# A change to a kernel

A Trainium2 kernel in raw Bass. Each change is traced through the code before it is run; then its result is given, and at the end why.

## The inputs

From the reference program:

~~~python
kernel_name = 'mk_adaln_d1_jaxref_r8_5ae1de'
~~~

The reference program's inputs, by name, type and shape:

~~~text
L0_attn_input_tensor: float32 [4, 1024, 128]
L0_attn_attention_mask: int32 [8, 512]
L0_attn_Wq: float32 [128, 128]
L0_attn_bq: float32 [128]
L0_attn_Wk: float32 [128, 128]
L0_attn_bk: float32 [128]
L0_attn_Wv: float32 [128, 128]
L0_attn_bv: float32 [128]
L0_attn_Wd: float32 [128, 128]
L0_attn_bd: float32 [128]
L0_attn_gamma: float32 [128]
L0_attn_beta: float32 [128]
L0_ffn_W_exp: float32 [128, 512]
L0_ffn_b_exp: float32 [512]
L0_ffn_up_weights: float32 [9, 256, 2, 2]
L0_ffn_up_bias: float32 [512]
L0_ffn_down_weights: float32 [9, 256, 2, 2]
L0_ffn_W_con: float32 [512, 128]
L0_ffn_b_con: float32 [128]
L0_ffn_down_bias: float32 [128]
L0_c: float32 [4, 128]
L0_wmod: float32 [128, 768]
~~~

## The kernel

This version passes the check below. Parts that the changes do not touch are left out, as marked.

~~~python
from contextlib import ExitStack
import concourse.bass as bass
from concourse import mybir
ALU = mybir.AluOpType
ACT = mybir.ActivationFunctionType
AX_X = mybir.AxisListType.X
AX_XY = mybir.AxisListType.XY
F32 = mybir.dt.float32
BF16 = mybir.dt.bfloat16
P = 128
TILES = 4
LN_EPS = 1e-5
ATTN_LN_EPS = 1e-12
ATTN_EPS = 1e-6
GATE_FLOOR = 0.25
def adaln_block_kernel(nc, x_in, Wq, bq, Wk, bk, Wv, bv, Wd, bd, gamma, beta, W_exp, b_exp, up_w, up_bias,
                       down_w, W_con, b_con, down_bias, c_in, wmod, out):
    B, S, D = x_in.shape
    HID = W_exp.shape[1]
    CH = HID // P
    NS = up_w.shape[0]
    HEADS, HD = 16, D // 16
    GROUPS = B * S // (TILES * P)
    PER_B = GROUPS // B
    assert D == P and PER_B == 2 and CH == 4 and NS == 9 and GROUPS == 8
    SMALL = NS - 2
    x_v = x_in.rearrange("b (p j) d -> p b j d", p=P)
    out_v = out.rearrange("b (p j) d -> p b j d", p=P)
    with ExitStack() as ctx:
        def sb(name, shape, dt=F32):
            return ctx.enter_context(nc.sbuf_tensor(name, shape, dt))
        def sem(name):
            return ctx.enter_context(nc.semaphore(name))
        bank = [ctx.enter_context(nc.psum_tensor(f"bank{i}", [P, 512], F32)) for i in range(8)]
# ... lines 35 to 55 left out
        w_raw = sb("w_raw", [P, 4, P])
        wT = sb("wT", [P, 4, P])
        wmod_s = sb("wmod_s", [P, 6 * D])
        bias_1 = sb("bias_1", [P, 2 + B])
        bias_h = sb("bias_h", [P, 2, 2 + B], BF16)
# ... lines 61 to 63 left out
        fb_row = sb("fb_row", [P, 2])
        bv_row = sb("bv_row", [1, D])
        vb_row = sb("vb_row", [1, B, D])
        sh3 = sb("sh3", [3, B, D], BF16)
        gamma_rep = sb("gamma_rep", [P, D])
        beta_rep = sb("beta_rep", [P, D])
        sig = sb("sig", [P, 3, B])
        sc = sb("sc", [P, B])
        sc_rep = sb("sc_rep", [P, B, P])
        modc = sb("modc", [P, 6, B])
        gbw = sb("gbw", [P, 3, B])
        gbc = sb("gbc", [P, 2, B])
        bsum = sb("bsum", [P, 1])
        scale_rep = sb("scale_rep", [P, B, D])
        ga_rep = sb("ga_rep", [P, B, D])
        ga_sign = sb("ga_sign", [P, B, D])
# ... lines 80 to 133 left out
        reps_in = sem("reps_in")
        bv_in = sem("bv_in")
        x_ld = [sem(f"x_ld{g}") for g in range(GROUPS)]
        raw_in = [sem(f"raw_in{i}") for i in range(2)]
# ... lines 138 to 153 left out
        sc_ready = sem("sc_ready")
        sc_rep_ready = sem("sc_rep_ready")
        modT_ready = sem("modT_ready")
        modc_step = sem("modc_step")
        modc_ready = sem("modc_ready")
        mod_rep = sem("mod_rep")
        rep_copied = sem("rep_copied")
        ga_copied = sem("ga_copied")
        gate_step = sem("gate_step")
        gate_ready = sem("gate_ready")
        gate_b = sem("gate_b")
        bias_step = sem("bias_step")
        bias_ready = sem("bias_ready")
        vb_mm = sem("vb_mm")
        vb_ready = sem("vb_ready")
        sh_mm = sem("sh_mm")
        sh_ready = sem("sh_ready")
        gates_mm = sem("gates_mm")
        fsel_step = sem("fsel_step")
        prod_step = [sem(f"prod_step{i}") for i in range(2)]
# ... lines 174 to 184 left out
        relu_ready = sem("relu_ready")
        exp_ready = sem("exp_ready")
        phi_ready = sem("phi_ready")
        sums_done = sem("sums_done")
        g_saved = sem("g_saved")
        gT_mm = sem("gT_mm")
        gT_saved = sem("gT_saved")
# ... lines 192 to 244 left out
        def tiles(buf, g, w=D):
            return buf[:, bass.ds(g * TILES, TILES), 0:w]
        def used(eng, s, value):
            if not isinstance(value, int) or value > 0:
                eng.wait_ge(s, value)
        def apart(eng):
            eng.nop(nofuse=True)
        def bc(ap, shape):
            return ap.to_broadcast(shape)
        def per_tile(rep, b):
            return bc(rep[:, bass.ds(b, 1), :], [P, TILES, D])
        def region(t):
            return (8 * t, 8) if t < 2 else (4 * 2 ** t, 4 * 2 ** t)
        def products(eng, i, stages):
            def part(t):
                n = 2 ** (t + 1)
                if t == NS - 1:
                    return t_mat[:, i, :, :].rearrange("p c n -> p (c n)")
                return prod[:, i, 4 * n - 8:8 * n - 8]
            for t in stages:
                if t == 0:
                    w = raw[:, i, 0:8].rearrange("p (k o i) -> p k i o", k=2, o=2)
                    for k in range(2):
                        ins = eng.tensor_copy(part(0).rearrange("p (k i o) -> p k i o", k=2, i=2)[:, k], w[:, k])
                    ins.then_inc(prod_step[i], 1)
                elif t == 1:
                    eng.wait_ge(prod_step[i], 1)
                    w = raw[:, i, 8:16].rearrange("p (l o i) -> p i o l", o=2, i=2)
                    for h in range(2):
                        ins = eng.tensor_tensor(
                            part(1).rearrange("p (h c o l) -> p h c o l", h=2, c=2, o=2)[:, h],
                            bc(part(0).rearrange("p (h c l) -> p h c l", h=2, c=2)[:, h].unsqueeze(2), [P, 2, 2, 2]),
                            bc(w[:, h].unsqueeze(1), [P, 2, 2, 2]), ALU.mult)
                    ins.then_inc(prod_step[i], 1)
                else:
                    if t == 2:
                        eng.wait_ge(fsel_step, 2 * i + 2)
                    eng.wait_ge(prod_step[i], t)
                    eng.tensor_tensor(part(t).rearrange("p (c o l) -> p c o l", c=CH, o=2),
                                      bc(part(t - 1).rearrange("p (c l) -> p c l", c=CH).unsqueeze(2), [P, CH, 2, 2 ** t]),
                                      bc(fsel[:, i, 2 ** (t + 1):2 ** (t + 2)].rearrange("p (o l) -> p o l", o=2)
                                         .unsqueeze(1), [P, CH, 2, 2 ** t]),
                                      ALU.mult).then_inc(t_ready[i] if t == NS - 1 else prod_step[i], 1)
        block = ctx.enter_context(nc.Block())
        @block.sync
        def _(sp):
# ... lines 291 to 294 left out
            sp.dma_start(rows[3:7, :], up_bias.rearrange("(a d) -> a d", d=P)).then_inc(rows_in, 16)
            sp.dma_start(bv_row[:, :], bv.rearrange("(a d) -> a d", a=1)).then_inc(bv_in, 16)
            for g in range(2, GROUPS):
                h = g % 2 * 4
# ... lines 299 to 317 left out
            def store(b, k):
                g = 2 * b + k
                sp.wait_ge(out_ready, g + 1)
                sp.dma_start(out_v[:, bass.ds(b, 1), 4 * k:4 * k + 4, :].squeeze(1),
                             tiles(x, g)).then_inc(stored, 16)
            with sp.Fori(0, B) as b:
                store(b, 0)
                store(b, 1)
            sp.wait_ge(stored, 16 * GROUPS)
        @block.gpsimd
        def _(pool):
            pool.memset(ident[:, :], 0.0).then_inc(id_zero, 1)
            pool.wait_ge(id_zero, 1)
            pool.affine_select(out=ident[:, :], in_=ident[:, :], compare_op=ALU.not_equal, fill=1.0, base=0,
                               pattern=[[-1, P]], channel_multiplier=1).then_inc(id_ready, 1)
            pool.memset(power[:, :], -0.5).then_inc(power_ready, 1)
            pool.memset(eps1[:, :], LN_EPS).then_inc(power_ready, 1)
            pool.memset(eps23[:, 0:4], ATTN_LN_EPS).then_inc(power_ready, 1)
            pool.memset(eps23[:, 4:8], LN_EPS).then_inc(power_ready, 1)
            pool.memset(ones[:, :], 1.0).then_inc(const_ready, 1)
            pool.memset(ones_bf[:, :], 1.0).then_inc(const_ready, 1)
            pool.memset(r[:, :, D:D + 1], 1.0).then_inc(const_ready, 1)
            def ln1(b):
                s = slice(8 * b, 8 * b + 8)
                pool.wait_ge(ln1_stats, 2 * b + 2)
                pool.tensor_tensor(ve1[:, s], mv1[:, s, 1], eps1[:, :], ALU.add).then_inc(ln1_pool, 1)
                pool.tensor_scalar(nm1[:, s], mv1[:, s, 0], -1.0, None, ALU.mult).then_inc(ln1_pool, 1)
                pool.wait_ge(ln1_pool, 3 * b + 2)
                pool.tensor_tensor(rs1[:, s], ve1[:, s], power[:, :], ALU.pow).then_inc(ln1_pool, 1)
                pool.wait_ge(ln1_pool, 3 * b + 3)
                pool.tensor_tensor(nb1[:, s], nm1[:, s], rs1[:, s], ALU.mult).then_inc(ln1_scale, 1)
            pool.wait_ge(power_ready, 4)
            ln1(0)
            pool.memset(head_mask[:, :], 1.0).then_inc(mask_step, 1)
            hm = head_mask[:, :].rearrange("p (h e) -> p h e", e=HD)
            pool.wait_ge(mask_step, 1)
            pool.affine_select(out=hm, in_=hm, compare_op=ALU.is_ge, fill=0.0, base=0,
                               pattern=[[-HD, HEADS], [0, HD]], channel_multiplier=1).then_inc(mask_step, 1)
            pool.wait_ge(mask_step, 2)
            pool.affine_select(out=hm, in_=hm, compare_op=ALU.is_ge, fill=0.0, base=HD - 1,
                               pattern=[[HD, HEADS], [0, HD]], channel_multiplier=-1).then_inc(mask_step, 1)
            ln1(1)
            pool.wait_ge(rep_copied, 1)
            def scale_r(b, k):
                g = 2 * b + k
                pool.wait_ge(n1a_ready, g + 1)
                pool.wait_ge(n1v_ready, g + 1)
                apart(pool)
                pool.tensor_tensor(tiles(r, g), n1[:, k, :, :], per_tile(scale_rep, b), ALU.mult).then_inc(r_ready, 1)
            scale_r(0, 0)
            scale_r(0, 1)
            ln1(2)
            scale_r(1, 0)
            scale_r(1, 1)
            ln1(3)
            with pool.Fori(2, B) as b:
                scale_r(b, 0)
                scale_r(b, 1)
            pool.wait_ge(raw_in[1], 16 * (NS - 1))
            products(pool, 1, range(NS))
            def divisor(b, k):
                g = 2 * b + k
                used(pool, den_ready, g)
                apart(pool)
                pool.tensor_tensor(qk[:, :, :], tiles(q, g), per_tile(ks_rep, b), ALU.mult).then_inc(qks_ready, 1)
            def step_b(b, k, attn=True, prev=True, more=True):
                g = 2 * b + k
                if prev:
                    bp = b - 1 + k
                    pool.wait_ge(nh_ready, g)
                    apart(pool)
                    pool.tensor_tensor(nh[:, 1 - k, :, :], nh[:, 1 - k, :, :], per_tile(gg_rep, bp),
                                       ALU.mult).then_inc(nhg_ready, 1)
                if more:
                    if k == 0:
                        divisor(b, 1)
                    else:
                        divisor(b + 1, 0)
                if attn:
                    pool.tensor_tensor(tiles(x, g), tiles(x, g), per_tile(gbeta_rep, b), ALU.add).then_inc(xb_ready, 1)
                lo, hi = (0 if attn else 4), (8 if prev else 4)
                if attn:
                    pool.wait_ge(ln2_stats, g + 1)
                if prev:
                    pool.wait_ge(ln3_stats, g)
                    used(pool, n3a_ready, g - 1)
                    used(pool, n3v_ready, g - 1)
                used(pool, nh_ready, g - 1)
                pool.tensor_tensor(ve[:, lo:hi], mv[:, k, lo:hi, 1], eps23[:, lo:hi], ALU.add).then_inc(ln_pool, 1)
                pool.tensor_scalar(nm[:, lo:hi], mv[:, k, lo:hi, 0], -1.0, None, ALU.mult).then_inc(ln_pool, 1)
                pool.wait_ge(ln_pool, 3 * g + 2)
                pool.tensor_tensor(rs[:, k, lo:hi], ve[:, lo:hi], power[:, lo:hi], ALU.pow).then_inc(ln_pool, 1)
# ... lines 410 to 421 left out
            def gate_w_down(b):
                apart(pool)
                pool.tensor_tensor(w_down_g[:, bass.ds(b, 1), :, :].squeeze(1), w_down[:, :, :],
                                   bc(gb_rep[:, bass.ds(b, 1), :], [P, CH, D]), ALU.mult).then_inc(wdg_ready, 1)
            step_b(1, 0)
            pool.wait_ge(wdg_ready, 1)
# ... lines 428 to 438 left out
        def _(sc_e):
            sc_e.dma_start(c4[:, :], c_in).then_inc(c_ld, 16)
            sc_e.dma_start(wmod_s[:, :], wmod).then_inc(wmod_in, 16)
            sc_e.preload_act_table(ACT.Exp)
            sc_e.wait_ge(cT_ready, 1)
# ... lines 444 to 446 left out
            sc_e.wait_ge(wT_ready, 1)
            sc_e.copy(wT[:, :, :], bank[1][:, :].rearrange("p (a b) -> p a b", a=4)).then_inc(wT_copied, 1)
            def norm1(b, k):
                g = 2 * b + k
                sc_e.wait_ge(ln1_scale, b + 1)
                used(sc_e, n1T_ready, g - 1)
                used(sc_e, r_ready, g - 1)
                apart(sc_e)
                for t in range(2):
                    s = g * TILES + t
                    ins = sc_e.activation(n1[:, k, t, :], x[:, bass.ds(s, 1), :].squeeze(1), ACT.Identity,
                                          bias=nb1[:, bass.ds(s, 1)], scale=rs1[:, bass.ds(s, 1)])
                ins.then_inc(n1a_ready, 1)
            def shift_scale(b, k):
                g = 2 * b + k
                sc_e.wait_ge(n1T_ready, g + 1)
                used(sc_e, qk_ready, 2 * (g - 1))
                apart(sc_e)
                sc_e.activation(hT[:, k, :], bank[k][:, :], ACT.Identity, bias=modc[:, 0, bass.ds(b, 1)],
                                scale=modc[:, 1, bass.ds(b, 1)]).then_inc(hT_ready, 1)
            def exps(b, k):
                g = 2 * b + k
                for h in range(2):
                    sc_e.wait_ge(qk_ready, 2 * g + h + 1)
                    used(sc_e, phi_ready, 2 * (g - 1) + h + 1)
                    sc_e.activation(ev[:, h, :], bank[2 + 2 * k + h][:, :], ACT.Relu, bias=1.0,
                                    scale=-1.0).then_inc(relu_ready, 1)
                for h in range(2):
                    sc_e.wait_ge(relu_ready, 2 * g + h + 1)
                    sc_e.activation(e[:, h, :], ev[:, h, :], ACT.Exp, scale=-1.0).then_inc(exp_ready, 1)
            def step_a(b, k, norm=True):
                g = 2 * b + k
                shift_scale(b, k)
                if norm:
                    norm1(b + 1, k)
                if not isinstance(b, int) or g > 0:
                    exps(b - 1 + k, 1 - k)
            norm1(0, 0)
            norm1(0, 1)
            sc_e.wait_ge(modc_ready, 1)
            shift_scale(0, 0)
            shift_scale(0, 1)
            exps(0, 0)
            norm1(1, 0)
            sc_e.wait_ge(gates_mm, 1)
            sc_e.copy(ga_rep[:, :, :], bank[7][:, :].rearrange("p (a b) -> p a b", a=B)).then_inc(ga_copied, 1)
            norm1(1, 1)
            with sc_e.Fori(1, B - 1) as b:
# ... lines 495 to 502 left out
            def save_t_down(ic):
                sc_e.wait_ge(td_mm, ic + 1)
                sc_e.copy(t_down[:, ic, :].rearrange("q (p c) -> q c p", c=CH),
                          bank[7 - ic % 2][:, :].rearrange("q (c p) -> q c p", c=CH)).then_inc(td_saved, 1)
# ... lines 507 to 514 left out
            def attn_T(b, k):
                g = 2 * b + k
                sc_e.wait_ge(qnT_mm, g + 1)
                used(sc_e, attn_mm, g - 1)
                sc_e.copy(qT[:, k, :], bank[0][:, :]).then_inc(qT_ready, 1)
            def norm2(b, k):
                g = 2 * b + k
                sc_e.wait_ge(ln_scale, g + 1)
                used(sc_e, x1_ready, g - 1)
                for t in range(TILES):
                    ins = sc_e.activation(nh[:, k, t, :], hs[:, k, t, :], ACT.Identity,
                                          bias=nb[:, k, t:t + 1], scale=rs[:, k, t:t + 1])
                ins.then_inc(nh_ready, 1)
            def ffn_in_T(b, k):
                g = 2 * b + k
                sc_e.wait_ge(n3T_mm, g + 1)
                used(sc_e, up_mm, CH * (g - 1))
                apart(sc_e)
                sc_e.activation(h3T[:, k, :], bank[2][:, :], ACT.Identity, bias=modc[:, 3, bass.ds(b, 1)],
                                scale=modc[:, 4, bass.ds(b, 1)]).then_inc(h3T_ready, 1)
            def gelu(b, k, c):
                g = 2 * b + k
                sc_e.wait_ge(up_mm, CH * g + c + 1)
                if c == 0:
                    used(sc_e, down_mm, g - 1)
                sc_e.activation(act[:, k, c, :], bank[3 + c % 3][:, :], ACT.Gelu,
                                bias=b_up[:, c:c + 1]).then_inc(gelu_done, 1)
            def norm3(b, k):
                g = 2 * b + k
                sc_e.wait_ge(ln_scale, g + 1)
                used(sc_e, n3T_mm, g - 2)
                apart(sc_e)
                for t in range(2):
                    ins = sc_e.activation(n3[:, 1 - k, t, :], x[:, bass.ds(TILES * (g - 1) + t, 1), :].squeeze(1),
                                          ACT.Identity, bias=nb[:, k, 4 + t:5 + t], scale=rs[:, k, 4 + t:5 + t])
                ins.then_inc(n3a_ready, 1)
            def step_b(b, k, attn=True, ffn=True, norm=True, more=True):
                if ffn:
                    ffn_in_T(b - 1, k)
# ... lines 554 to 591 left out
        def _(dve):
            def stats1(g):
                dve.wait_ge(x_ld[g], 16)
                used(dve, ln1_stats, g - 1)
                for t in range(TILES):
                    ins = dve.bn_stats(bn1[:, g % 2, t, :], x[:, g * TILES + t, :])
                ins.then_inc(bn1_done, 1)
                dve.wait_ge(bn1_done, g + 1)
                for t in range(TILES):
                    ins = dve.bn_aggr(mv1[:, g * TILES + t, :], bn1[:, g % 2, t, :])
                ins.then_inc(ln1_stats, 1)
# ... lines 603 to 607 left out
            dve.wait_ge(bits_step, 1)
            dve.tensor_scalar(nbits[:, :], bits[:, :], -1.0, 1.0, ALU.mult, ALU.add).then_inc(bits_step, 1)
            stats1(0)
            dve.wait_ge(silu_exp, 1)
            dve.tensor_scalar(sig[:, 1, :], sig[:, 0, :], 1.0, None, ALU.add).then_inc(silu_step, 1)
            dve.wait_ge(silu_step, 1)
            dve.reciprocal(sig[:, 2, :], sig[:, 1, :]).then_inc(silu_step, 1)
            dve.wait_ge(silu_step, 2)
            dve.tensor_tensor(sc[:, :], bank[0][:, 0:B], sig[:, 2, :], ALU.mult).then_inc(sc_ready, 1)
            dve.wait_ge(sc_ready, 1)
            dve.tensor_copy(sc_rep[:, :, :], bc(sc[:, :].unsqueeze(2), [P, B, P])).then_inc(sc_rep_ready, 1)
            stats1(1)
            dve.wait_ge(modT_ready, 1)
            dve.tensor_copy(modc[:, :, :], bank[5][:, 0:24].rearrange("p (j b) -> p j b", j=6)).then_inc(modc_step, 1)
            dve.wait_ge(modc_step, 1)
            for j in (1, 4):
                ins = dve.tensor_scalar(modc[:, j, :], modc[:, j, :], 1.0, None, ALU.add)
            ins.then_inc(modc_ready, 1)
            dve.wait_ge(cols_ready, 1)
            dve.tensor_copy(cols[:, :], bank[3][:, 0:7]).then_inc(cols_copied, 1)
            dve.wait_ge(cols_copied, 1)
            dve.wait_ge(modc_step, 1)
            dve.tensor_scalar(bias_1[:, 0:2], cols[:, 0:2], 1.0, None, ALU.add)
            dve.tensor_scalar(bias_1[:, 2:], modc[:, 0, :], cols[:, 2:3], None, ALU.add).then_inc(bias_step, 1)
            dve.wait_ge(bias_step, 1)
            dve.tensor_copy(bias_h[:, 0, :], bias_1[:, :]).then_inc(bias_step, 1)
            dve.wait_ge(bias_step, 2)
            dve.tensor_copy(bias_p[:, :, 0], bias_h[:, 0, :])
            dve.tensor_tensor(bias_f[:, :], bias_1[:, :], bias_h[:, 0, :], ALU.subtract).then_inc(bias_step, 1)
            dve.wait_ge(bias_step, 3)
            dve.tensor_copy(bias_h[:, 1, :], bias_f[:, :]).then_inc(bias_step, 1)
            dve.wait_ge(bias_step, 4)
            dve.tensor_copy(bias_p[:, :, 1], bias_h[:, 1, :])
            dve.tensor_tensor(bias_p[:, :, 2], bias_f[:, :], bias_h[:, 1, :], ALU.subtract).then_inc(bias_step, 1)
            def norm1(b, k):
                g = 2 * b + k
                dve.wait_ge(ln1_scale, b + 1)
                used(dve, n1T_ready, g - 1)
                used(dve, r_ready, g - 1)
                apart(dve)
                for t in range(2, TILES):
                    s = g * TILES + t
                    ins = dve.tensor_scalar(n1[:, k, t, :], x[:, bass.ds(s, 1), :].squeeze(1),
                                            rs1[:, bass.ds(s, 1)], nb1[:, bass.ds(s, 1)], ALU.mult, ALU.add)
                ins.then_inc(n1v_ready, 1)
            norm1(0, 0)
            norm1(0, 1)
            stats1(2)
            stats1(3)
            dve.wait_ge(parts_mm, 1)
            dve.tensor_copy(bias3[:, :], bank[4][0:3, 0:2 * D]).then_inc(bias_ready, 1)
            def replicas(h):
                dve.wait_ge(mod_rep, h + 1)
                dve.wait_ge(bd_in, 16)
                for b in range(2 * h, 2 * h + 2):
                    m = bank[6 + h][:, b % 2 * 2 * D:][:, 0:2 * D]
                    dve.tensor_scalar(scale_rep[:, b, :], m[:, D:2 * D], 1.0, None, ALU.add).then_inc(rep_copied, 1)
                    dve.tensor_tensor(shift_rep[:, b, :], m[:, 0:D], bd_rep[:, :], ALU.add).then_inc(rep_copied, 1)
            dve.wait_ge(vb_mm, 1)
            dve.wait_ge(bv_in, 16)
            dve.tensor_tensor(vb_row[:, :, :], bank[2][0:1, :].rearrange("p (a b) -> p a b", a=B),
                              bc(bv_row[:, :].unsqueeze(1), [1, B, D]), ALU.add).then_inc(vb_ready, 1)
            dve.wait_ge(mod_rep, 1)
            dve.tensor_scalar(scale_rep[:, :, :], bank[6][:, :].rearrange("p (a b) -> p a b", a=B), 1.0, None,
                              ALU.add).then_inc(rep_copied, 1)
            dve.nop().then_inc(g_saved, 1)
            stats1(4)
            stats1(5)
            def weights(i, t, bit):
                at, n = region(t)
                return raw[:, bass.ds(i, 1), at:at + n].squeeze(1).rearrange("p (l o i) -> p i o l", o=2, i=2)[:, bit]
            def chosen(i, t):
                return fsel[:, bass.ds(i, 1), 2 ** (t + 1):2 ** (t + 2)].squeeze(1).rearrange("p (o l) -> p o l", o=2)
            def select_clear(i):
                for t in range(2, NS):
                    ins = dve.tensor_scalar(chosen(i, t), weights(i, t, 0), nbits[:, t - 2:t - 1], None, ALU.mult)
                ins.then_inc(fsel_step, 1)
            def select_set(i):
                dve.wait_ge(fsel_step, 2 * i + 1)
                apart(dve)
                for t in range(2, NS):
                    ins = dve.scalar_tensor_tensor(out=chosen(i, t), in0=weights(i, t, 1), scalar=bits[:, t - 2:t - 1],
                                                   in1=chosen(i, t), op0=ALU.mult, op1=ALU.add)
                ins.then_inc(fsel_step, 1)
            def phi(b, k):
                g = 2 * b + k
                dve.wait_ge(sums_done, g + 1)
                for h in range(2):
                    dve.wait_ge(exp_ready, 2 * g + h + 1)
                    em = e[:, h, :].rearrange("p (t w d) -> p t w d", t=2, w=2)
                    pv = bank[2 + 2 * k + h][:, :].rearrange("p (t w d) -> p t w d", t=2, w=2)
                    dve.tensor_tensor(kf[:, k, 2 * h:2 * h + 2, :], em[:, :, 1, :], pv[:, :, 1, :], ALU.max)
                    dve.tensor_tensor(q[:, bass.ds(TILES * g + 2 * h, 2), :], em[:, :, 0, :], pv[:, :, 0, :],
                                      ALU.max).then_inc(phi_ready, 1)
            def save_g(b):
                dve.wait_ge(sums_done, 2 * b + 4)
                dve.tensor_copy(gs[:, bass.ds(b, 1), :].squeeze(1), bank[6][:, 0:D + 1]).then_inc(g_saved, 1)
            def step_a(b, k, norm=True):
                g = 2 * b + k
                if norm:
                    norm1(b + 1, k)
                if not isinstance(b, int) or g > 0:
                    phi(b - 1 + k, 1 - k)
            norm1(1, 0)
            phi(0, 0)
            norm1(1, 1)
            stats1(6)
            stats1(7)
            for i in range(2):
                dve.wait_ge(raw_in[i], 16 * (NS - 1))
            with dve.Fori(1, B - 1) as b:
                step_a(b, 0)
                select_clear(b - 1)
                step_a(b, 1)
                select_set(b - 1)
                save_g(b - 1)
            step_a(B - 1, 0, norm=False)
            products(dve, 0, range(NS - 2))
            step_a(B - 1, 1, norm=False)
            save_g(B - 2)
            products(dve, 0, (NS - 2,))
            phi(B - 1, 1)
            save_g(B - 1)
            dve.wait_ge(g_saved, B + 1)
            dve.tensor_scalar(ks_eps[:, :], gs[:, :, D], ATTN_EPS, None, ALU.add).then_inc(ks_eps_ready, 1)
            dve.wait_ge(ks_eps_ready, 1)
            for b in range(B):
                ins = dve.tensor_scalar(ks_diag[:, b, :], ident[:, :], ks_eps[:, b:b + 1], None, ALU.mult)
            ins.then_inc(ks_diag_ready, 1)
            dve.wait_ge(ga_copied, 1)
            dve.tensor_scalar(ga_sign[:, :, :], ga_rep[:, :, :], 0.0, 2.0, ALU.is_ge, ALU.mult).then_inc(gate_step, 1)
            dve.scalar_tensor_tensor(out=ga_abs[:, :, :], in0=ga_rep[:, :, :], scalar=-1.0, in1=ga_rep[:, :, :],
                                     op0=ALU.mult, op1=ALU.max).then_inc(gate_step, 1)
            dve.wait_ge(gate_step, 2)
            dve.tensor_scalar(ga_abs[:, :, :], ga_abs[:, :, :], GATE_FLOOR, None, ALU.max).then_inc(gate_step, 1)
            dve.wait_ge(gate_step, 3)
            dve.scalar_tensor_tensor(out=ga_rep[:, :, :], in0=ga_sign[:, :, :], scalar=-1.0, in1=ga_abs[:, :, :],
                                     op0=ALU.add, op1=ALU.mult).then_inc(gate_ready, 1)
            dve.wait_ge(ks_mm, 1)
            dve.tensor_copy(ks_row[:, :, :], bank[3][0:1, :].rearrange("p (a b) -> p a b", a=B)).then_inc(ks_saved, 1)
            dve.wait_ge(ffn_in, 80)
            dve.tensor_tensor(bsum[:, :], fb_row[:, 0:1], fb_row[:, 1:2], ALU.add).then_inc(gate_b, 1)
            dve.tensor_scalar(gbw[:, 0, :], modc[:, 5, :], 0.0, 2.0, ALU.is_ge, ALU.mult).then_inc(gate_b, 1)
            dve.scalar_tensor_tensor(out=gbw[:, 1, :], in0=modc[:, 5, :], scalar=-1.0, in1=modc[:, 5, :],
                                     op0=ALU.mult, op1=ALU.max).then_inc(gate_b, 1)
            dve.wait_ge(gate_b, 3)
            dve.tensor_scalar(gbw[:, 2, :], gbw[:, 1, :], GATE_FLOOR, None, ALU.max).then_inc(gate_b, 1)
            dve.wait_ge(gate_b, 4)
            dve.scalar_tensor_tensor(out=gbc[:, 0, :], in0=gbw[:, 0, :], scalar=-1.0, in1=gbw[:, 2, :],
                                     op0=ALU.add, op1=ALU.mult).then_inc(gate_b, 1)
            dve.wait_ge(gate_b, 5)
            dve.tensor_scalar(gbc[:, 1, :], gbc[:, 0, :], bsum[:, 0:1], None, ALU.mult).then_inc(gate_b, 1)
            dve.wait_ge(kv_mm, 1)
            dve.wait_ge(mask_step, 3)
            dve.tensor_tensor(kvT[:, :, :], bank[5][:, :].rearrange("p (a b) -> p a b", a=B),
                              bc(head_mask[:, :].unsqueeze(1), [P, B, P]), ALU.mult).then_inc(kv_saved, 1)
            def divide(b, k):
                g = 2 * b + k
# ... lines 766 to 773 left out
                dve.tensor_tensor(qn[:, k, :, :].rearrange("p t (h e) -> p (t h) e", e=HD),
                                  tiles(q, g).rearrange("p t (h e) -> p (t h) e", e=HD),
                                  bc(z[:, :].unsqueeze(2), [P, TILES * HEADS, HD]), ALU.mult).then_inc(qn_ready, 1)
            def step_b(b, k, attn=True, prev=True, more=True, final=True, norm=True):
                g = 2 * b + k
                if attn:
# ... lines 780 to 782 left out
                    dve.tensor_tensor(hs[:, k, :, :], bank[1][:, :].rearrange("p (t d) -> p t d", t=TILES),
                                      tiles(r, g), ALU.add).then_inc(hs_ready, 1)
                    dve.wait_ge(hs_ready, g + 1)
                    used(dve, ln2_stats, g)
# ... lines 787 to 793 left out
                if prev:
                    dve.wait_ge(nhg_ready, g)
                    dve.wait_ge(xb_ready, g)
                    dve.tensor_tensor(tiles(x, g - 1), nh[:, 1 - k, :, :], tiles(x, g - 1), ALU.add).then_inc(x1_ready, 1)
                    dve.wait_ge(x1_ready, g)
                    used(dve, ln3_stats, g - 1)
# ... lines 800 to 811 left out
                if final:
                    dve.wait_ge(down_mm, g - 2)
                    dve.tensor_tensor(tiles(x, g - 3), bank[7 - k][:, :].rearrange("p (t d) -> p t d", t=TILES),
                                      tiles(x, g - 3), ALU.add).then_inc(out_ready, 1)
                if norm:
                    dve.wait_ge(ln_scale, g + 1)
                    used(dve, n3T_mm, g - 2)
                    apart(dve)
                    for t in range(2, TILES):
                        ins = dve.tensor_scalar(n3[:, 1 - k, t, :], x[:, bass.ds(TILES * (g - 1) + t, 1), :].squeeze(1),
                                                rs[:, k, 4 + t:5 + t], nb[:, k, 4 + t:5 + t], ALU.mult, ALU.add)
                    ins.then_inc(n3v_ready, 1)
            divide(0, 0)
# ... lines 825 to 828 left out
            for b in range(B):
                ins = dve.tensor_scalar(gb_diag[:, b, :], ident[:, :], gbc[:, 0, b:b + 1], None, ALU.mult)
            ins.then_inc(gb_diag_ready, 1)
            dve.wait_ge(fb_step, 1)
            dve.tensor_copy(fb_p[:, :, 0], fb_h[:, 0, :])
            dve.tensor_tensor(fb_f[:, :], gbc[:, 1, :], fb_h[:, 0, :], ALU.subtract).then_inc(fb_step, 1)
            dve.wait_ge(fb_step, 2)
            dve.tensor_copy(fb_h[:, 1, :], fb_f[:, :]).then_inc(fb_step, 1)
            dve.wait_ge(fb_step, 3)
            dve.tensor_copy(fb_p[:, :, 1], fb_h[:, 1, :])
            dve.tensor_tensor(fb_p[:, :, 2], fb_f[:, :], fb_h[:, 1, :], ALU.subtract).then_inc(fb_step, 1)
            step_b(0, 1, final=False)
            dve.wait_ge(bup_mm, 1)
            dve.tensor_tensor(b_up[:, :], bank[5][:, 0:CH], cols[:, 3:7], ALU.add).then_inc(bup_saved, 1)
            step_b(1, 0, final=False)
            dve.wait_ge(gb_ready, 1)
            dve.wait_ge(wdown_saved, 1)
            dve.tensor_tensor(w_down_g[:, 0, :, :], w_down[:, :, :], bc(gb_rep[:, 0:1, :], [P, CH, D]),
                              ALU.mult).then_inc(wdg_ready, 1)
            step_b(1, 1)
            with dve.Fori(2, B - 1) as b:
                step_b(b, 0)
                step_b(b, 1)
            step_b(B - 1, 0)
            step_b(B - 1, 1, more=False)
            step_b(B, 0, attn=False, more=False)
            step_b(B, 1, attn=False, prev=False, more=False, norm=False)
            step_b(B + 1, 0, attn=False, prev=False, more=False, norm=False)
        @block.tensor
        def _(pe):
            pe.wait_ge(id_ready, 1)
            pe.wait_ge(c_ld, 16)
            pe.transpose(bank[0][:, 0:B], c4[:, :], ident[0:B, 0:B]).then_inc(cT_ready, 1)
            pe.wait_ge(wmod_in, 16)
            pe.wait_ge(sc_ready, 1)
            for j in range(6):
                ins = pe.matmul(bank[5][:, 4 * j:4 + 4 * j], wmod_s[:, j * D:(j + 1) * D], sc[:, :],
                                start=True, stop=True)
            ins.then_inc(modT_ready, 1)
            pe.wait_ge(sc_rep_ready, 1)
            for j, done in ((1, mod_rep), (2, gates_mm)):
                for b in range(B):
                    ins = pe.matmul(bank[5 + j][:, b * D:(b + 1) * D], sc_rep[:, b, :], wmod_s[:, j * D:(j + 1) * D],
                                    start=True, stop=True)
                ins.then_inc(done, 1)
            pe.wait_ge(rows_in, 64)
            pe.transpose(bank[3][:, 0:7], rows[:, :], ident[0:7, 0:7]).then_inc(cols_ready, 1)
            pe.wait_ge(w_in, 64)
            for i in range(4):
                ins = pe.transpose(bank[1][:, i * P:(i + 1) * P], w_raw[:, i, :], ident[:, :])
            ins.then_inc(wT_ready, 1)
            def transposes1(b, k):
                g = 2 * b + k
                pe.wait_ge(n1a_ready, g + 1)
                pe.wait_ge(n1v_ready, g + 1)
                used(pe, hT_ready, g - 1)
                for t in range(TILES):
                    ins = pe.transpose(bank[k][:, t * P:(t + 1) * P], n1[:, k, t, :], ident[:, :])
                ins.then_inc(n1T_ready, 1)
            def qk_product(b, k):
                g = 2 * b + k
                pe.wait_ge(hT_ready, g + 1)
                for t in range(TILES):
                    if t % 2 == 0:
                        used(pe, phi_ready, 2 * (g - 2) + t // 2 + 1)
                    o = bank[2 + 2 * k + t // 2][:, t % 2 * 256:t % 2 * 256 + 256]
                    pe.matmul(o, ones_bf[0:3, :], bias3[:, :], start=True, stop=False)
                    ins = pe.matmul(o, hT[:, k, t * P:(t + 1) * P], wT[:, 0:2, :], start=False, stop=True)
                    if t % 2:
                        ins.then_inc(qk_ready, 1)
            def sums(b, k):
                g = 2 * b + k
                pe.wait_ge(phi_ready, 2 * g + 2)
                pe.wait_ge(r_ready, g + 1)
                if k == 0:
                    pe.wait_ge(g_saved, b + 1)
                for t in range(TILES):
                    ins = pe.matmul(bank[6][:, 0:D + 1], kf[:, k, t, :], r[:, bass.ds(TILES * g + t, 1), :].squeeze(1),
                                    start=(k == 0 and t == 0), stop=(k == 1 and t == TILES - 1))
                ins.then_inc(sums_done, 1)
            def step_a(b, k):
                g = 2 * b + k
                transposes1(b + k, 1 - k)
                qk_product(b, k)
                if not isinstance(b, int) or b > 0:
                    sums(b - 1, k)
            transposes1(0, 0)
            pe.wait_ge(bias_step, 5)
            for w in range(2):
                ins = pe.transpose(bank[4][0:3, w * D:(w + 1) * D], bias_p[:, w, :], ident[:, :])
            ins.then_inc(parts_mm, 1)
            pe.wait_ge(wT_copied, 1)
            transposes1(0, 1)
            for b in range(B):
                ins = pe.matmul(bank[2][0:1, b * D:(b + 1) * D], modc[:, 0, b:b + 1], wT[:, 2, :], start=True, stop=True)
            ins.then_inc(vb_mm, 1)
            pe.wait_ge(bias_ready, 1)
            pe.wait_ge(vb_ready, 1)
            pe.wait_ge(const_ready, 3)
            qk_product(0, 0)
            qk_product(0, 1)
            transposes1(1, 0)
            pe.nop().then_inc(sums_done, 2)
            with pe.Fori(1, B - 1) as b:
                step_a(b, 0)
                step_a(b, 1)
            step_a(B - 1, 0)
            pe.wait_ge(ffn_in, 80)
            pe.wait_ge(ga_copied, 1)
            for c in range(CH):
                ins = pe.transpose(bank[7][:, c * P:(c + 1) * P],
                                   wexp_s[:, :].rearrange("d (p c) -> d c p", c=CH)[:, c], ident[:, :])
            ins.then_inc(wexpT_mm, 1)
            qk_product(B - 1, 1)
            sums(B - 2, 1)
            sums(B - 1, 0)
            sums(B - 1, 1)
            def t_down_transposes(ic):
                if ic < 2:
                    pe.wait_ge(wexpT_saved, 1)
                    pe.wait_ge(sh_ready, 1)
                else:
                    pe.wait_ge(td_saved, ic - 1)
                for c in range(CH):
                    ins = pe.transpose(bank[7 - ic % 2][:, c * P:(c + 1) * P], t_mat[:, 1, c, ic * P:(ic + 1) * P],
                                       ident[:, :])
                ins.then_inc(td_mm, 1)
            pe.wait_ge(g_saved, B + 1)
            pe.wait_ge(phi_ready, 2 * GROUPS)
            for b in range(B):
                ins = pe.transpose(bank[2][:, b * P:(b + 1) * P], gs[:, b, 0:D], ident[:, :])
            ins.then_inc(gT_mm, 1)
            for b in range(B):
                ins = pe.matmul(bank[3][0:1, b * P:(b + 1) * P], gs[:, b, D:D + 1], ident[:, :], start=True, stop=True)
            ins.then_inc(ks_mm, 1)
            for b in range(B):
                ins = pe.transpose(bank[6][0:3, b * P:(b + 1) * P], bias_p[:, 2 + b, :], ident[:, :])
            ins.then_inc(sh_mm, 1)
            pe.wait_ge(ks_diag_ready, 1)
            pe.matmul(bank[4][:, :], ones[:, :], ks_diag[:, :, :], start=True, stop=True).then_inc(ksrep_mm, 1)
            pe.wait_ge(gT_saved, 1)
            pe.wait_ge(ks_saved, 1)
            for b in range(B):
                pe.matmul(bank[5][:, b * P:(b + 1) * P], wT[:, 2, :], gT[:, b, :], start=True, stop=False)
                ins = pe.matmul(bank[5][:, b * P:(b + 1) * P], vb_row[:, b, :], ks_row[:, b, :], start=False, stop=True)
            ins.then_inc(kv_mm, 1)
            pe.wait_ge(kv_saved, 1)
            for b in range(B):
                ins = pe.matmul(bank[2][:, b * P:(b + 1) * P], kvT[:, b, :], wT[:, 3, :], start=True, stop=True)
            ins.then_inc(m_mm, 1)
            def q_transposes(b, k):
                g = 2 * b + k
                pe.wait_ge(qn_ready, g + 1)
                used(pe, qT_ready, g)
                for t in range(TILES):
                    ins = pe.transpose(bank[0][:, t * P:(t + 1) * P], qn[:, k, t, :], ident[:, :])
                ins.then_inc(qnT_mm, 1)
            def attention(b, k):
                g = 2 * b + k
                used(pe, hs_ready, g)
                apart(pe)
                pe.matmul(bank[1][:, :], ones_bf[0:3, :], bc(sh3[:, bass.ds(b, 1), :], [3, TILES, D]),
                          start=True, stop=False, skip_group_check=True)
                pe.wait_ge(qT_ready, g + 1)
                for t in range(TILES):
                    ins = pe.matmul(bank[1][:, t * P:(t + 1) * P], qT[:, k, t * P:(t + 1) * P],
                                    m_mat[:, bass.ds(b, 1), :].squeeze(1), start=False, stop=True, skip_group_check=True)
                ins.then_inc(attn_mm, 1)
            def transposes3(b, k):
                g = 2 * b + k
                pe.wait_ge(n3a_ready, g + 1)
                pe.wait_ge(n3v_ready, g + 1)
                used(pe, h3T_ready, g)
                for t in range(TILES):
                    ins = pe.transpose(bank[2][:, t * P:(t + 1) * P], n3[:, k, t, :], ident[:, :])
                ins.then_inc(n3T_mm, 1)
            def up(b, k, c):
                g = 2 * b + k
                if c == 0:
                    pe.wait_ge(h3T_ready, g + 1)
                used(pe, gelu_done, CH * g + (0, -2, -1, 1)[c])
                pe.matmul(bank[3 + c % 3][:, :], w_up[:, c * P:(c + 1) * P], h3T[:, k, :],
                          start=True, stop=True).then_inc(up_mm, 1)
            def down(b, k, c):
                g = 2 * b + k
                if c == 0:
                    used(pe, out_ready, g - 1)
                    pe.wait_ge(wdg_ready, b + 1)
                    apart(pe)
                    pe.matmul(bank[6 + k][:, :], ones_bf[0:3, :], bc(fb3[:, bass.ds(b, 1), :], [3, TILES, D]),
                              start=True, stop=False, skip_group_check=True)
                pe.wait_ge(gelu_done, CH * g + c + 1)
                apart(pe)
                for t in range(TILES):
                    ins = pe.matmul(bank[6 + k][:, t * P:(t + 1) * P], act[:, k, c, t * P:(t + 1) * P],
                                    w_down_g[:, bass.ds(b, 1), c, :].squeeze(1), start=False, stop=(c == CH - 1),
                                    skip_group_check=True)
                if c == CH - 1:
                    ins.then_inc(down_mm, 1)
            def step_b(b, k, last=True, more=True):
                if last:
                    down(b - 2 + k, 1 - k, 2)
# ... lines 1031 to 1064 left out
            pe.wait_ge(m_saved, 1)
            pe.matmul(bank[2][:, :], ones[:, :], gb_diag[:, :, :], start=True, stop=True).then_inc(gb_mm, 1)
            pe.wait_ge(fb_step, 4)
            pe.wait_ge(td_saved, CH)
# ... lines 1069 to 1073 left out
            def w_down_product(c):
                for ic in range(CH):
                    ins = pe.matmul(bank[3][:, c * P:(c + 1) * P], t_down[:, ic, c * P:(c + 1) * P], wcon_s[:, ic, :],
                                    start=(ic == 0), stop=(ic == CH - 1))
                return ins
# ... lines 1079 to 1098 left out
_INS = ['L0_attn_input_tensor', 'L0_attn_Wq', 'L0_attn_bq', 'L0_attn_Wk', 'L0_attn_bk', 'L0_attn_Wv', 'L0_attn_bv',
# ... lines 1100 to 1102 left out
_OUTS = [((4, 1024, 128), 'float32')]
def kernel(**inputs):
# ... lines 1105 to 1110 left out
    for name in _INS:
        a = _np.ascontiguousarray(inputs[name])
        arrays[f"in_{name}_dram"] = a
        args.append(nc.dram_tensor(f"in_{name}_dram", a.shape, _mybir.dt.from_np(a.dtype), kind="ExternalInput").ap())
    for i, (shape, dtype) in enumerate(_OUTS):
        dt = _mybir.dt.from_np(_np.dtype(dtype))
        args.append(nc.dram_tensor(f"out_{i}_dram", shape, dt, kind="ExternalOutput").ap())
# ... lines 1118 to 1122 left out
~~~

## The check

Each version is built for the chip and then run in the instruction-level simulator with its race detector on. The run must end, and the outputs must be finite and agree with the reference within bounds. A version can fail by a data race, a semaphore race, a deadlock, NaN or inf, wrong values, a read of memory that it has not written, or a refusal by the build. The simulator fills memory that was never written with NaN and refuses most reads of bytes that still belong to an earlier tile.

## Change 1, to the kernel above

~~~diff
--- before.py
+++ after.py
@@ -356,7 +356,6 @@
             pool.wait_ge(mask_step, 2)
             pool.affine_select(out=hm, in_=hm, compare_op=ALU.is_ge, fill=0.0, base=HD - 1,
                                pattern=[[HD, HEADS], [0, HD]], channel_multiplier=-1).then_inc(mask_step, 1)
-            ln1(1)
             pool.wait_ge(rep_copied, 1)
             def scale_r(b, k):
                 g = 2 * b + k
@@ -366,6 +365,7 @@
                 pool.tensor_tensor(tiles(r, g), n1[:, k, :, :], per_tile(scale_rep, b), ALU.mult).then_inc(r_ready, 1)
             scale_r(0, 0)
             scale_r(0, 1)
+            ln1(1)
             ln1(2)
             scale_r(1, 0)
             scale_r(1, 1)
@@ -652,25 +652,14 @@
                 ins.then_inc(n1v_ready, 1)
             norm1(0, 0)
             norm1(0, 1)
+            dve.wait_ge(mod_rep, 1)
+            dve.tensor_scalar(scale_rep[:, :, :], bank[6][:, :].rearrange("p (a b) -> p a b", a=B), 1.0, None,
+                              ALU.add).then_inc(rep_copied, 1)
+            dve.nop().then_inc(g_saved, 1)
             stats1(2)
             stats1(3)
             dve.wait_ge(parts_mm, 1)
             dve.tensor_copy(bias3[:, :], bank[4][0:3, 0:2 * D]).then_inc(bias_ready, 1)
-            def replicas(h):
-                dve.wait_ge(mod_rep, h + 1)
-                dve.wait_ge(bd_in, 16)
-                for b in range(2 * h, 2 * h + 2):
-                    m = bank[6 + h][:, b % 2 * 2 * D:][:, 0:2 * D]
-                    dve.tensor_scalar(scale_rep[:, b, :], m[:, D:2 * D], 1.0, None, ALU.add).then_inc(rep_copied, 1)
-                    dve.tensor_tensor(shift_rep[:, b, :], m[:, 0:D], bd_rep[:, :], ALU.add).then_inc(rep_copied, 1)
-            dve.wait_ge(vb_mm, 1)
-            dve.wait_ge(bv_in, 16)
-            dve.tensor_tensor(vb_row[:, :, :], bank[2][0:1, :].rearrange("p (a b) -> p a b", a=B),
-                              bc(bv_row[:, :].unsqueeze(1), [1, B, D]), ALU.add).then_inc(vb_ready, 1)
-            dve.wait_ge(mod_rep, 1)
-            dve.tensor_scalar(scale_rep[:, :, :], bank[6][:, :].rearrange("p (a b) -> p a b", a=B), 1.0, None,
-                              ALU.add).then_inc(rep_copied, 1)
-            dve.nop().then_inc(g_saved, 1)
             stats1(4)
             stats1(5)
             def weights(i, t, bit):
@@ -713,6 +702,10 @@
             norm1(1, 1)
             stats1(6)
             stats1(7)
+            dve.wait_ge(vb_mm, 1)
+            dve.wait_ge(bv_in, 16)
+            dve.tensor_tensor(vb_row[:, :, :], bank[5][0:1, :].rearrange("p (a b) -> p a b", a=B),
+                              bc(bv_row[:, :].unsqueeze(1), [1, B, D]), ALU.add).then_inc(vb_ready, 1)
             for i in range(2):
                 dve.wait_ge(raw_in[i], 16 * (NS - 1))
             with dve.Fori(1, B - 1) as b:
@@ -865,18 +858,19 @@
                 ins = pe.matmul(bank[5][:, 4 * j:4 + 4 * j], wmod_s[:, j * D:(j + 1) * D], sc[:, :],
                                 start=True, stop=True)
             ins.then_inc(modT_ready, 1)
-            pe.wait_ge(sc_rep_ready, 1)
-            for j, done in ((1, mod_rep), (2, gates_mm)):
-                for b in range(B):
-                    ins = pe.matmul(bank[5 + j][:, b * D:(b + 1) * D], sc_rep[:, b, :], wmod_s[:, j * D:(j + 1) * D],
-                                    start=True, stop=True)
-                ins.then_inc(done, 1)
             pe.wait_ge(rows_in, 64)
             pe.transpose(bank[3][:, 0:7], rows[:, :], ident[0:7, 0:7]).then_inc(cols_ready, 1)
             pe.wait_ge(w_in, 64)
             for i in range(4):
                 ins = pe.transpose(bank[1][:, i * P:(i + 1) * P], w_raw[:, i, :], ident[:, :])
             ins.then_inc(wT_ready, 1)
+            def replicate_mod(j, done):
+                for b in range(B):
+                    ins = pe.matmul(bank[5 + j][:, b * D:(b + 1) * D], sc_rep[:, b, :], wmod_s[:, j * D:(j + 1) * D],
+                                    start=True, stop=True)
+                ins.then_inc(done, 1)
+            pe.wait_ge(sc_rep_ready, 1)
+            replicate_mod(1, mod_rep)
             def transposes1(b, k):
                 g = 2 * b + k
                 pe.wait_ge(n1a_ready, g + 1)
@@ -919,14 +913,15 @@
             ins.then_inc(parts_mm, 1)
             pe.wait_ge(wT_copied, 1)
             transposes1(0, 1)
-            for b in range(B):
-                ins = pe.matmul(bank[2][0:1, b * D:(b + 1) * D], modc[:, 0, b:b + 1], wT[:, 2, :], start=True, stop=True)
-            ins.then_inc(vb_mm, 1)
             pe.wait_ge(bias_ready, 1)
-            pe.wait_ge(vb_ready, 1)
             pe.wait_ge(const_ready, 3)
             qk_product(0, 0)
             qk_product(0, 1)
+            replicate_mod(2, gates_mm)
+            pe.wait_ge(modc_ready, 1)
+            for b in range(B):
+                ins = pe.matmul(bank[5][0:1, b * D:(b + 1) * D], modc[:, 0, b:b + 1], wT[:, 2, :], start=True, stop=True)
+            ins.then_inc(vb_mm, 1)
             transposes1(1, 0)
             pe.nop().then_inc(sums_done, 2)
             with pe.Fori(1, B - 1) as b:
@@ -968,6 +963,7 @@
             pe.matmul(bank[4][:, :], ones[:, :], ks_diag[:, :, :], start=True, stop=True).then_inc(ksrep_mm, 1)
             pe.wait_ge(gT_saved, 1)
             pe.wait_ge(ks_saved, 1)
+            pe.wait_ge(vb_ready, 1)
             for b in range(B):
                 pe.matmul(bank[5][:, b * P:(b + 1) * P], wT[:, 2, :], gT[:, b, :], start=True, stop=False)
                 ins = pe.matmul(bank[5][:, b * P:(b + 1) * P], vb_row[:, b, :], ks_row[:, b, :], start=False, stop=True)
~~~

### Trace

1. Hunks in order.
 - Pool: `ln1(1)` moves from before `wait_ge(rep_copied, 1)` to after `scale_r(0, 1)`. It touches ln1_stats, ln1_pool and ln1_scale.
 - DVE: the `scale_rep` read of bank 6 and the `g_saved` nop move ahead of `stats1(2)`. The unused `replicas` goes.
 - DVE: the `vb_row` add moves after `stats1(7)` and reads `bank[5][0:1, :]` instead of bank 2.
 - PE: the mod products split into `replicate_mod(1, mod_rep)` on bank 6, after the weight transposes, and `replicate_mod(2, gates_mm)` on bank 7, after `qk_product(0, 1)`.
 - PE: the vb products move from bank 2 before `qk_product(0, 0)` to bank 5 after `qk_product(0, 1)`, with a new `wait_ge(modc_ready, 1)`.
 - PE: `wait_ge(vb_ready, 1)` moves to just before the kv products.

2. Does the Pool move starve anyone? `scale_r(0, 0)` needs n1a_ready 1, n1v_ready 1 and rep_copied 1. `norm1(0, 0)` on ACT and on DVE needs only ln1_scale 1, from `ln1(0)`. rep_copied comes from DVE after mod_rep, and PE reaches mod_rep after sc_rep_ready, rows_in, w_in and id_ready, none of which needs `ln1(1)`. Then `ln1(1)` waits ln1_stats 4, which `stats1(3)` supplies. `norm1(1, 0)` waits ln1_scale 2, n1T_ready 1 and r_ready 1, all reachable. The ln1_pool constants 3b+2 and 3b+3 still hold, because the ln1 calls remain in order 0, 1, 2, 3. No cycle there.

3. Is the earlier `g_saved` nop safe, given that a nop is not a completion signal? `sums(0, 0)` overwrites bank 6 after g_saved 1 and also `wait_ge(r_ready, g + 1)` with g=0. r_ready 1 requires Pool past `pool.wait_ge(rep_copied, 1)`, which is attached to the DVE read of bank 6 itself. That chain orders the read before the overwrite.

4. Does DVE block PE with the later vb add? DVE order is now norm1(0,*), scale_rep, stats 2 and 3, bias3, stats 4 and 5, norm1(1,0), phi(0,0), norm1(1,1), stats 6 and 7, then vb_mm. PE needs bias_ready before `qk_product(0, 0)`, and bias3 comes before the vb wait. `phi(0, 0)` waits sums_done 1, supplied by `pe.nop().then_inc(sums_done, 2)` after `transposes1(1, 0)`. That transpose needs n1a_ready 3 and n1v_ready 3; DVE's norm1(1,0) precedes phi(0,0), and ACT's follows exps(0,0), which needs only qk_ready 1 and 2. vb_mm is incremented before that transpose. bv_in comes from the SP load. No wait circle appears.

5. The gate product: ACT waits gates_mm 1 after norm1(1,0). PE issues it after qk_product(0,1), which needs hT_ready 2 from ACT's `shift_scale(0, 1)`, earlier in ACT's stream. Bank 7 has its next printed writer behind `pe.wait_ge(ga_copied, 1)`. The move is harmless.

6. Bank 2 for the first qk group: the old vb_ready wait before `qk_product(0, 0)` protected the DVE read of bank 2. That read has left bank 2, so dropping the wait exposes nothing. Bank 3 holds cols, read before bias_step reaches 5, for which PE waits before the bias transposes. Bank 4 holds the bias parts, closed by `pe.wait_ge(bias_ready, 1)`.

7. What is live in bank 5 when vb is written? In `qk_product(0, 1)`, `bank[2 + 2 * k + t // 2]` with k=1 gives bank 4 for t=0,1 and bank 5 for t=2,3. So all 512 columns of bank 5, on all 128 partitions, hold the biased q/k products of group g=1, tiles 2 and 3. qk_ready becomes 4 at their end.

8. Who consumes them, and when? ACT runs `exps(0, 1)` from `step_a(1, 0)` in the loop, and it reads `bank[2 + 2 * k + h]` = bank 5 for h=1. DVE runs `phi(0, 1)` from its own `step_a(1, 0)` and reads bank 5 as `pv`. Neither has run before the loop: the pre-loop calls are exps(0,0) and phi(0,0) only, on banks 2 and 3.

9. PE between those points runs `pe.matmul(bank[5][0:1, b * D:(b + 1) * D], modc[:, 0, b:b + 1], wT[:, 2, :], start=True, stop=True)` for b=0..3. Columns 0:128, 128:256, 256:384 and 384:512 are overwritten on partition 0. The new wait, modc_ready, protects only the modc operand; nothing waits for phi_ready 4. With start=True the data is replaced, not added. Other partitions keep their data, since start=True clears only bits, and those only on partitions 0-31.

10. Is this a race or an ordered overwrite? ACT reaches exps(0,1) after `shift_scale(1, 0)`, which waits n1T_ready 3. The third n1T_ready increment is on `transposes1(1, 0)`, issued after the vb products, and the Trainium skill's TensorE page says MATMULs complete in program order. So ACT's read always follows the overwrite. phi(0,1) waits exp_ready 4, also behind it. The overwrite is ordered and deterministic: both readers see the vb rows.

11. The next write of bank 5 is `qk_product(1, 1)`, t=2, waiting phi_ready 2*(3-2)+1+1 = 4. phi(0,1) sits after the vb add on DVE, so the vb_row read is finished. vb_row is itself correct.

12. One more pair: DVE's vb_row read of bank 5 and ACT's Relu read of bank 5 in exps(0,1). DVE starts on vb_mm 1, ACT on n1T_ready 3 and qk_ready 4; no printed edge orders the two. The Trainium skill's PSUM page counts reads by two engines on one bank and quadrant as a collision if simultaneous. Both are reads, so no data depends on the order, and whether they overlap depends on timing. This is possible, not certain.

13. Size of the damage: partition 0, tiles 2 and 3 of g=1 are tokens j=6 and j=7 of batch 0 (`(p j)` layout). Their 128 k and 128 q values become shift-through-Wv rows of the four batches. The q error changes the attention of both tokens; the wrong kf rows enter `sums(0, 1)` and disturb batch 0's g sums. Both are finite: ACT computes exp of a non-positive value and DVE takes a max, so no NaN arises. LayerNorms later divide by the spread, which keeps the two tokens' error visible.

14. Moved vb_ready wait: PE's kv products read `vb_row` after `pe.wait_ge(vb_ready, 1)`. The increment comes before DVE's loop, so this closes.

15. Weighing: no deadlock, unwritten read or illegal operand was found. The overwrite of live q/k products on partition 0 of bank 5 happens on every schedule. The unordered pair of reads is only possible, and the check's bounds are the remaining doubt for two tokens' error. The forecast is that the run ends with finite outputs that disagree with the reference.

Verdict before the run: it gives wrong values (chance of passing: 8 in 100).

### Result

The version failed with a data race.

~~~text
PsumBankConflict: PSUM bank conflict (core 0): Activation READ(bank5) and the earlier DVE READ(bank5) both use PSUM bank 5, partitions 0-31, and nothing orders them: the earlier instruction is DVE instruction #103 and engine Activation is only synchronized with DVE instructions through #84.
Prior Instruction I-1082 : DVE TensorTensor wait:S[bv_in]>=16 out=[dt.float32@vb_row_set:[[512, 1], [1, 512]]] in=[dt.float32@bank5_set:[[512, 1], [1, 512]], dt.float32@bv_row_set:[[128, 1], [0, 4], [1, 128]]] op=AluOpType.add  update:S[vb_ready]++1
Current Instruction I-573 : ACT Activation wait:S[phi_ready]>=R[Activation_tmp_570] out=[dt.float32@ev_set+512:[[1024, 128], [1, 512]]] in=[dt.float32@bank5_set:[[512, 128], [1, 512]], 1, -1, 0] func=ActivationFunctionType.Relu  update:S[relu_ready]++1
~~~

## Trying a fix

Step 12 found this pair: DVE #103, I-1082, is the `vb_row` add; Activation I-573 is the Relu of `exps(0, 1)`, synchronized only through DVE #84. Step 9's overwrite shares the root, bank 5. Bank 7 is idle after `ga_copied`, curing both.

~~~diff
--- before.py
+++ after.py
@@ -705,5 +705,5 @@
             dve.wait_ge(vb_mm, 1)
             dve.wait_ge(bv_in, 16)
-            dve.tensor_tensor(vb_row[:, :, :], bank[5][0:1, :].rearrange("p (a b) -> p a b", a=B),
+            dve.tensor_tensor(vb_row[:, :, :], bank[7][0:1, :].rearrange("p (a b) -> p a b", a=B),
                               bc(bv_row[:, :].unsqueeze(1), [1, B, D]), ALU.add).then_inc(vb_ready, 1)
             for i in range(2):
@@ -920,6 +920,7 @@
             replicate_mod(2, gates_mm)
             pe.wait_ge(modc_ready, 1)
+            pe.wait_ge(ga_copied, 1)
             for b in range(B):
-                ins = pe.matmul(bank[5][0:1, b * D:(b + 1) * D], modc[:, 0, b:b + 1], wT[:, 2, :], start=True, stop=True)
+                ins = pe.matmul(bank[7][0:1, b * D:(b + 1) * D], modc[:, 0, b:b + 1], wT[:, 2, :], start=True, stop=True)
             ins.then_inc(vb_mm, 1)
             transposes1(1, 0)
~~~

ACT's gate copy leaves bank 7 before the vb products, and `vb_mm` orders the DVE read behind them. The `wexpT_mm` transposes follow `phi_ready` waits whose increments come after that read on DVE. The new wait could deadlock, but ACT reaches the copy from `exps(0, 0)` and `norm1(1, 0)` without `vb_mm` or `transposes1(1, 0)`. Bank 5 keeps its q/k products. Left-out lines are the remaining doubt. Chance of passing: 90 in 100.

The patched version passed the check.

The run confirms that with the vb products and their read in bank 7 the check passes; the patched version was not run on a chip. The patch cures the reported pair and removes the overwrite, which no run tested alone. It adds an order: PE now reaches `transposes1(1, 0)` only after ACT's gate copy. By the code, placing the wait and the products after that call would avoid this order.

## Why change 1 failed

The rule, from the message and the Trainium skill's PSUM page: accesses by two engines to one bank and quadrant must be ordered, two reads included. Before the change the DVE read used bank 2, and `pe.wait_ge(vb_ready, 1)` stood before `qk_product(0, 0)`, so every later use of that bank came behind it.

On a chip this is harm. Colliding reads raise `PSUM_COLLISION` and mostly return wrong data when they overlap, and the overwrite on partition 0 happens on every schedule (values not run).

The trace in hindsight. Step 12 found the reported pair and its missing edge, and called it "possible, not certain". Step 15 then ranked it below the overwrite. The assumption was that an unordered pair counts only if the two reads overlap in time. The check runs a race detector, which needs only the missing edge, and that edge is missing on every schedule. The run also stopped at the read, before outputs were compared. The printed waits already gave this: nothing ACT waits for before its bank 5 Relu follows `vb_ready`.

Step 12 also said that no data depends on the order. That is false, since colliding readers mostly get wrong data.

The overwrite in steps 7 to 10 is real by the code. Its effect on the outputs was not run.

To carry over. When a scratch result moves to another PSUM bank, list every earlier and later read or write of that bank by another engine, and require an order for each cross-engine pair on the same quadrant, reads included. The order may run through one semaphore or through a chain of waits over other engines. Rank a missing edge as certain under a race detector, ahead of any wrong value.
